# A change to a kernel

A Trainium2 kernel in raw Bass for eight cores. Each change is traced through the code before it is run; then its result is given, and at the end why.

## The inputs

The reference program's inputs, by name, type and shape, before any split over the cores:

~~~text
x: float32 [64, 256, 256]
ctx_1024: float32 [64, 120, 256]
mask_BxSxS2_bf1: bool [64, 256, 120]
g_xattn: float32 [1]
g_ffn: float32 [1]
L0_xattn_Wk: float32 [256, 256]
L0_xattn_bk: float32 [256]
L0_xattn_Wq: float32 [256, 256]
L0_xattn_bq: float32 [256]
L0_xattn_Wv: float32 [256, 256]
L0_xattn_bv: float32 [256]
L0_xattn_Wo: float32 [256, 256]
L0_xattn_bo: float32 [256]
L0_ffn_w_router: float32 [256, 16]
L0_ffn_w_fc: float32 [16, 256, 128]
L0_ffn_w_gate: float32 [16, 256, 128]
L0_ffn_w_proj: float32 [16, 128, 256]
~~~

## The kernel

This version passes the check below. Parts that the changes do not touch are left out, as marked.

~~~python
from contextlib import ExitStack
import numpy as np
import concourse.bass as bass
from concourse import mybir
F32 = mybir.dt.float32
F32R = mybir.dt.float32r
BF16 = mybir.dt.bfloat16
U8 = mybir.dt.uint8
U32 = mybir.dt.uint32
ACT = mybir.ActivationFunctionType
ALU = mybir.AluOpType
AX = mybir.AxisListType.X
CORES = 8
ROWS = 64
B, T, C, S2, H = ROWS // CORES, 256, 256, 120, 16
P = 128
HD = C // H
TT = T // P
CC = C // P
E, K, HE = 16, 2, 128
CAP = K * T // E
GB = 4
GROUPS = B // GB
QK = 4 * HD
HP = P // QK
NBLK = H // HP
SP2 = 128
MH = 8
BIG = float(2 ** 30)
EPS = 1e-5
SLOTS = E * CAP
QCH = SLOTS // P
EPC = P // CAP
LAST = B - 1
# ... lines 35 to 41 left out
        self.sem, self.names = sem, names
    def upto(self, name, n=0):
        return n * len(self.names) + self.names.index(name) + 1
def build(nc, x, ctx_in, mask, g_x, g_f, Wk, bk, Wq, bq, Wv, bv, Wo, bo, w_r, w_fc, w_gate, w_proj,
          c_ident, c_upper, c_causal, c_iota, c_first, c_shift, out):
    st = ExitStack()
    with st:
        def sb(name, shape, dt=F32):
            return st.enter_context(nc.sbuf_tensor(name, shape, dt))
        def sem(name):
            return st.enter_context(nc.semaphore(name))
        def steps(name, names):
            return Steps(sem(name), names.split())
        back_rows = sb("back_rows", [P, QCH * C])
        wo = back_rows[:, 0:CC * C].rearrange("p (c n) -> p c n", c=CC)
        wq, wkv = sb("wq", [P, 2, CC, C], F32R), sb("wkv", [P, 2, CC, 2 * C], F32R)
        wr = sb("wr", [P, CC, 2 * E])
        wg, wf = sb("wg", [P, E, CC, HE]), sb("wf", [P, E, CC, HE])
        wp = sb("wp", [P, E, C])
        biases = sb("biases", [P, QCH, C])
# ... lines 62 to 68 stand in the diff
        iota = sb("iota", [P, CAP])
        first = sb("first", [P, E])
        shift = sb("shift", [P, MH, S2], F32R)
        xin = sb("xin", [P, 2, TT, C])
        in_rows = sb("in_rows", [P, QCH * C])
        cin = in_rows[:, 0:2 * CC * S2].rearrange("p (n c k) -> p n c k", n=2, c=CC)
# ... lines 75 to 81 stand in the diff
        xn = turn_rows[:, 0]
        xnT = sb("xnT", [P, 2, CC, T], F32R)
        cT = sb("cT", [P, 2, CC, S2], F32R)
        yT = turn_rows[:, 1]
# ... lines 86 to 92 stand in the diff
        kf = in_rows[0:S2, 2 * CC * S2:2 * CC * S2 + C]
        kcat_all = sb("kcat", [P, H, 4, HD], F32R)
        kcat = kcat_all[0:S2]
        vext = sb("vext", [S2, 2, H, 2 * HD])
        rows_qy = sb("rows_qy", [P, 2, TT, C])
        qf, y = rows_qy[:, 0], rows_qy[:, 1]
        qcat = sb("qcat", [P, TT, H, 4, HD], F32R)
        qT = sb("qT", [P, NBLK, T], F32R)
        kbd = sb("kbd", [P, H, SP2], F32R)
# ... lines 102 to 104 left out
        rden = sb("rden", [P, TT, H])
        x1 = sb("x1", [P, B, TT, C])
# ... lines 107 to 109 left out
        xn2 = sb("xn2", [P, GB, TT, C])
        small = lambda n: sb(n, [P, TT, GB, E])
        prob, eq, p2, ohs, posd = (small(n) for n in "prob eq p2 ohs posd".split())
        glog = sb("glog", [P, GROUPS, TT, GB, E])
        pk, posc = small("pk"), small("posc")
        base = sb("base", [P, E])
        at, isum = sb("at", [P, TT, K, GB, E]), sb("isum", [P, TT, K, GB])
        idx = sb("idx", [P, GROUPS, TT, K, GB], U32)
        wk = sb("wk", [P, GROUPS, TT, K, GB])
        gm, gs, gr, wm1, m2, wm2 = (sb(n, [P, TT, GB]) for n in "gm gs gr wm1 m2 wm2".split())
        oh = sb("oh", [P, TT, K, GB, E], BF16)
        rk = sb("rk", [P, TT, K, GB, E])
        xh, xl = sb("xh", [P, GB, TT, C], F32R), sb("xl", [P, GB, TT, C], F32R)
        th = sb("th", [P, 2, 2, P])
        hid = sb("hid", [P, E, P])
        first_xnT = x1[:, LAST].rearrange("p t c -> p (t c)").rearrange("p (c t) -> p c t", c=CC)
        xe = work[:, :].rearrange("p (c e n) -> p c e n", c=CC, e=E)
        flat_rows = lambda a, n: a[:, :, :].rearrange("p a b -> p (a b)") if n == 2 else a[:, :, :, :].rearrange("p a b c -> p (a b c)")
        chunks = lambda a: a.rearrange("p (q c) -> p q c", q=QCH)
# ... lines 129 to 133 left out
        kbd_rows = flat_rows(kbd, 2)
# ... lines 135 to 146 left out
        ps = {f: [st.enter_context(nc.psum_tensor(f"ps_{f}{j}", [P, 512], F32)) for j in range(2)]
# ... lines 148 to 150 left out
        norm_bank = lambda b: ps["in"][0] if b < LAST else ps["out"][0]
# ... lines 152 to 154 left out
        ident_in, wk_in, wv_in, wq_in, bk_in, bq_in, bv_in = (sem(n) for n in "ident_in wk_in wv_in wq_in bk_in bq_in bv_in".split())
        causal_in, shift_in, gates_in, back_in, experts_in = (sem(n) for n in "causal_in shift_in gates_in back_in experts_in".split())
# ... lines 157 to 173 stand in the diff
        act_l = steps("act_l", "cT")
        act_a = steps("act_a", "xnT khi qhi0 kTa qT0a qT0b qT1a qT1b")
        pe_a = steps("pe_a", "xnT kv q kTa kTb qT0a qT0b qT1a qT1b")
        pe_b = steps("pe_b", " ".join(f"max{u}" for u in range(8)) + " shT0 shT1")
        dve_b = steps("dve_b", " ".join(f"max{u}" for u in range(8)))
# ... lines 179 to 209 left out
        staged_shift, staged_upper = work[:, 0:MH * S2], work[:, 1024:1024 + P]
# ... lines 211 to 216 left out
        CAUSAL = [(causal[:, :, :], c_causal)]
        SHIFT = [(staged_shift, c_shift)]
# ... lines 219 to 229 left out
        def _(sp):
# ... lines 231 to 240 left out
            sp.dma_start(xin[:, 0], x[0].rearrange("(t p) c -> p t c", p=P)).then_inc(x_in[0], 16)
# ... lines 242 to 245 left out
            sp.dma_start(msk[:, 0], mask[0].rearrange("(t p) k -> p t k", p=P)).then_inc(m_in[0], 16)
# ... lines 247 to 253 left out
            for m, entry in enumerate(EXPERTS):
                if m % 3 == 0:
                    sp.wait_ge(act_a.sem, act_a.upto("khi", m // 3 + 1))
# ... lines 257 to 266 left out
        def _(gp):
            def allowed(b):
                s = b % 2
# ... lines 270 to 276 stand in the diff
                nc.gpsimd.tensor_tensor(allow[:, :, :], allow[:, :, :], causal[:, :, :], ALU.mult).then_inc(gps_r.sem, 1)
            def mask_rows(b):
                s = b % 2
                gp.wait_ge(dve_r.sem, dve_r.upto("any", b))
# ... lines 281 to 295 stand in the diff
            def with_bias(b):
                s = b % 2
                gp.wait_ge(x_in[s], 16 * (b // 2 + 1))
                if b >= 2:
                    gp.wait_ge(dve_d.sem, dve_d.upto("x1", b - 2))
                nc.gpsimd.tensor_tensor(xb[:, s], xin[:, s], bob[:, :].unsqueeze(1).broadcast_to([P, TT, C]),
                                        ALU.add).then_inc(gps_x.sem, 1)
            def scale_out(b):
                gp.wait_ge(dve_d.sem, dve_d.upto("aggr", b))
                nc.gpsimd.tensor_tensor(veps2[:, :], mv2[:, :, 1], epst[:, :], ALU.add).then_inc(gps_d.sem, 1)
                gp.wait_ge(gps_d.sem, gps_d.upto("veps", b))
                nc.gpsimd.tensor_tensor(rstd2[:, :], veps2[:, :], power[:, :], ALU.pow).then_inc(gps_d.sem, 1)
            def low_half(b):
                gp.wait_ge(act_h.sem, act_h.upto("xh", b))
                nc.gpsimd.tensor_tensor(xl[:, b % GB], xn2[:, b % GB], xh[:, b % GB], ALU.subtract).then_inc(gps_h.sem, 1)
            def weigh(m):
                gp.wait_ge(dve_x.sem, dve_x.upto("take", m))
# ... lines 313 to 316 left out
            def gather(n):
                g, b, rows = n // GB, n % GB, gathered[n % ROWS_KEPT]
                gp.wait_ge(dve_t.sem, dve_t.upto("idx", g))
                gp.wait_ge(staged_out[n % STAGED], 16 * (n // STAGED + 1))
                if n >= ROWS_KEPT:
                    gp.wait_ge(dve_g.sem, dve_g.upto("fin", n - ROWS_KEPT))
                for t in range(TT):
                    for k in range(K):
                        nc.gpsimd.indirect_dma_start(rows[:, k, t, :], None, in_dram[n][:, :], bass.IndirectOffsetOnAxis(
                            ap=idx[:, g, t, k, b:b + 1], axis=0)).then_inc(rows_in[n % ROWS_KEPT], 16)
            def step(b):
# ... lines 328 to 333 stand in the diff
                    allowed(b + 2)
                if nxt:
                    with_bias(b + 1)
                if nxt2:
# ... lines 338 to 340 left out
                if nxt2:
                    mask_rows(b + 2)
                    low_context(b + 2)
            nc.gpsimd.memset(ones[:, :], 1.0).then_inc(gps_c.sem, 1)
            nc.gpsimd.memset(power[:, :], -0.5)
            nc.gpsimd.memset(epst[:, :], EPS).then_inc(gps_c.sem, 1)
            gp.wait_ge(gps_c.sem, gps_c.upto("scales"))
# ... lines 348 to 358 stand in the diff
            nc.gpsimd.tensor_tensor(wq[:, 1], staged_q, wq[:, 0], ALU.subtract).then_inc(gps_c.sem, 1)
            mask_rows(0)
            allowed(1)
            scale_in(1)
            gp.wait_ge(act_c.sem, act_c.upto("v_hi"))
            nc.gpsimd.tensor_tensor(wkv[:, 1, :, C:2 * C], staged_v, wkv[:, 0, :, C:2 * C], ALU.subtract).then_inc(gps_c.sem, 1)
            low_context(1)
            mask_rows(1)
            gp.wait_ge(dve_c.sem, dve_c.upto("tbo"))
# ... lines 368 to 374 left out
            gp.wait_ge(pe_m.sem, pe_m.upto(f"ds{GB - 1}{CC - 1}", GROUPS - 1))
            gather(1)
            weigh(1)
            gp.wait_ge(pe_m.sem, pe_m.upto("gf3", GROUPS - 1))
            gather(2)
            weigh(2)
            gp.wait_ge(pe_m.sem, pe_m.upto("gf7", GROUPS - 1))
            gather(3)
            gp.wait_ge(pe_o.sem, pe_o.upto("pj1", GATHERED + 1))
            gather(GB)
        @block.scalar
        def _(act):
            def load(n):
                s, b = n % 2, n - 2
                act.wait_ge(gps_x.sem, gps_x.upto("xb", b))
                act.dma_start(xin[:, s], x[n].rearrange("(t p) c -> p t c", p=P)).then_inc(x_in[s], 16)
                act.wait_ge(gps_r.sem, gps_r.upto("cast", b))
                act.dma_start(msk[:, s], mask[n].rearrange("(t p) k -> p t k", p=P)).then_inc(m_in[s], 16)
# ... lines 393 to 401 left out
            def split_context(b):
                act.wait_ge(c_in[b % 2], 16 * (b // 2 + 1))
# ... lines 404 to 409 stand in the diff
                               ps["in"][0][:, :].rearrange("p (c t) -> p c t", c=CC)).then_inc(act_a.sem, 1)
            def split_k(b):
                act.wait_ge(dve_a.sem, dve_a.upto("kf", b))
                nc.scalar.copy(kcat[:, :, 0:2, :], kf[:, :].rearrange("p (h d) -> p h d", h=H).unsqueeze(2)
                               .broadcast_to([S2, H, 2, HD])).then_inc(act_a.sem, 1)
            def split_q(b):
                act.wait_ge(dve_a.sem, dve_a.upto("qf", b))
                if b == 0:
                    act.wait_ge(dve_r.sem, dve_r.upto("row", 0))
                nc.scalar.activation(qcat[:, 0, :, 0:4:2, :], qf[:, 0, :].rearrange("p (h d) -> p h d", h=H)
                                     .unsqueeze(2).broadcast_to([P, H, 2, HD]), ACT.Copy,
                                     scale=qscale[:, b % 2, 0:1]).then_inc(act_a.sem, 1)
            def shifts(b):
                for f in range(H // MH):
                    act.wait_ge(pe_b.sem, pe_b.upto(f"shT{f}", b))
                    nc.scalar.copy(shiftT[:, f, :], ps["max"][f][:, 0:T]).then_inc(act_b.sem, 1)
# ... lines 426 to 430 left out
            def turn_k(b):
                act.wait_ge(pe_a.sem, pe_a.upto("kTa", b))
                blk = ps["score"][0][:, 0:4 * S2].rearrange("p (g k) -> p g k", g=4)
                nc.scalar.copy(kbd[0:QK, 0:8:2, 0:S2], blk[0:QK])
                nc.scalar.copy(kbd[QK:P, 1:8:2, 0:S2], blk[QK:P]).then_inc(act_a.sem, 1)
            def turn_q(b, t):
                for f in range(2):
                    act.wait_ge(pe_a.sem, pe_a.upto(f"qT{t}{'ab'[f]}", b))
                    nc.scalar.copy(qT[:, 4 * f:4 * f + 4, t * P:(t + 1) * P],
                                   ps["in"][f][:, :].rearrange("p (g t) -> p g t", g=4)).then_inc(act_a.sem, 1)
# ... lines 441 to 466 left out
            def gates(g):
                for u in range(E // 2):
# ... lines 469 to 472 left out
                    nc.scalar.activation(th[:, u % 2], gate, ACT.Tanh, scale=0.5).then_inc(act_m.sem, 1)
# ... lines 474 to 488 left out
            def outputs(n):
# ... lines 490 to 492 left out
                for f in range(2):
                    act.wait_ge(pe_o.sem, pe_o.upto(f"pj{f}", n))
                    nc.scalar.copy(dst[:, 2 * f:2 * f + 2, :], ps["out"][f][:, :]
                                   .rearrange("p (q c) -> p q c", q=2)).then_inc(act_o.sem, 1)
            def step(b):
# ... lines 498 to 506 stand in the diff
                    high_half(b - 2)
                if nxt:
                    split_k(b + 1)
# ... lines 510 to 533 left out
                if nxt:
                    turn_q(b + 1, 0)
                if cur:
                    values(b, 1)
# ... lines 538 to 548 stand in the diff
            nc.scalar.copy(wkv[:, 0, :, 0:C], staged_k).then_inc(act_c.sem, 1)
            act.wait_ge(wq_in, 16)
            nc.scalar.copy(wq[:, 0], staged_q).then_inc(act_c.sem, 1)
            split_q(0)
            act.wait_ge(gps_c.sem, gps_c.upto("zeros"))
# ... lines 554 to 559 stand in the diff
            act.wait_ge(gates_in, 16 * len(GATES))
            nc.scalar.activation(tg_x[:, :], tg_x[:, :], ACT.Tanh)
            nc.scalar.activation(tg_f[:, :], tg_f[:, :], ACT.Tanh).then_inc(act_c.sem, 1)
            for b in range(B + 1):
                step(b)
            gates(0)
# ... lines 566 to 580 left out
        def _(dve):
            V = nc.vector
            heads = lambda a: a.rearrange("p (h d) -> p h d", h=H)
# ... lines 584 to 592 left out
            def normed(src, mv_, rs_, dst):
                for t in range(TT):
                    ins = V.tensor_scalar(dst[:, t, :], src[:, t, :], mv_[:, t, 0:1], rs_[:, t:t + 1],
                                          ALU.subtract, ALU.mult)
# ... lines 597 to 625 stand in the diff
                                ALU.subtract).then_inc(dve_a.sem, 1)
# ... lines 627 to 637 stand in the diff
                    dve.wait_ge(pe_first.sem, pe_first.upto("v"))
# ... lines 639 to 648 stand in the diff
                dve.wait_ge(pe_a.sem, pe_a.upto("q", b))
                V.tensor_tensor(qf[:, :, :], ps["in"][1][:, :].rearrange("p (t c) -> p t c", t=TT),
                                bqb[:, :].unsqueeze(1).broadcast_to([P, TT, C]), ALU.add).then_inc(dve_a.sem, 1)
            def split_q(b):
                dve.wait_ge(dve_r.sem, dve_r.upto("row", b))
                scale = qscale[:, b % 2, 1:2]
                dve.wait_ge(dve_a.sem, dve_a.upto("qf", b))
                V.tensor_scalar(qcat[:, 1, :, 0:4:2, :], heads(qf[:, 1, :]).unsqueeze(2).broadcast_to([P, H, 2, HD]),
                                scale, None, ALU.mult).then_inc(dve_a.sem, 1)
                for t in range(TT):
                    if t:
                        dve.wait_ge(dve_a.sem, dve_a.upto("qhi1", b))
                    else:
                        dve.wait_ge(act_a.sem, act_a.upto("qhi0", b))
# ... lines 663 to 665 left out
                    ins.then_inc(dve_a.sem, 1)
            def turn_k(b):
                dve.wait_ge(pe_a.sem, pe_a.upto("kTb", b))
                blk = ps["score"][1][:, 0:4 * S2].rearrange("p (g k) -> p g k", g=4)
                V.tensor_copy(kbd[0:QK, 8:16:2, 0:S2], blk[0:QK])
                V.tensor_copy(kbd[QK:P, 9:16:2, 0:S2], blk[QK:P]).then_inc(dve_k.sem, 1)
            def heads_normed(b):
                yh = [bank[:, :].rearrange("p (h d) -> p h d", h=H) for bank in ps["out"]]
                for t in range(TT):
                    dve.wait_ge(pe_d.sem, pe_d.upto(f"yn{t}", b))
                    V.reciprocal(rden[:, t, :], yh[t][:, :, HD]).then_inc(dve_d.sem, 1)
# ... lines 677 to 688 left out
                dve.wait_ge(dve_d.sem, dve_d.upto("aggr", b))
                dve.wait_ge(gps_d.sem, gps_d.upto("rstd", b))
                if b >= GB:
                    dve.wait_ge(gps_h.sem, gps_h.upto("xl", b - GB))
# ... lines 693 to 701 left out
            def choose_first(g):
                dve.wait_ge(dve_gl.sem, dve_gl.upto("glog", g))
                V.tensor_reduce(gm[:, :, :], glog[:, g], AX, ALU.max).then_inc(dve_t.sem, 1)
                dve.wait_ge(dve_t.sem, dve_t.upto("gm", g))
                V.tensor_tensor(glog[:, g], glog[:, g], per_e(gm), ALU.subtract).then_inc(dve_t.sem, 1)
                dve.wait_ge(dve_t.sem, dve_t.upto("sub", g))
                V.scalar_tensor_tensor(rows_of(eq[:, :, :, :]), rows_of(glog[:, g]), 0.0, early, ALU.is_equal,
                                       ALU.mult).then_inc(dve_t.sem, 1)
                dve.wait_ge(dve_t.sem, dve_t.upto("sc1", g))
                V.tensor_reduce(wm1[:, :, :], eq[:, :, :, :], AX, ALU.max).then_inc(dve_t.sem, 1)
                dve.wait_ge(dve_t.sem, dve_t.upto("wm1", g))
                V.tensor_tensor(oh[:, :, 0], eq[:, :, :, :], per_e(wm1), ALU.is_equal).then_inc(dve_t.sem, 1)
            def choose_second(g):
                dve.wait_ge(dve_t.sem, dve_t.upto("oh1", g))
                dve.wait_ge(act_t.sem, act_t.upto("gex", g))
                V.scalar_tensor_tensor(tiles_of(p2[:, :, :, :]), tiles_of(oh[:, :, 0]), -2.0, tiles_of(prob[:, :, :, :]),
                                       ALU.mult, ALU.add).then_inc(dve_t.sem, 1)
                dve.wait_ge(dve_t.sem, dve_t.upto("p2", g))
                V.tensor_reduce(m2[:, :, :], p2[:, :, :, :], AX, ALU.max).then_inc(dve_t.sem, 1)
# ... lines 721 to 723 left out
                V.tensor_tensor(rows_of(eq[:, :, :, :]), rows_of(eq[:, :, :, :]), early, ALU.mult).then_inc(dve_t.sem, 1)
                dve.wait_ge(dve_t.sem, dve_t.upto("sc2", g))
                V.tensor_reduce(wm2[:, :, :], eq[:, :, :, :], AX, ALU.max).then_inc(dve_t.sem, 1)
                dve.wait_ge(dve_t.sem, dve_t.upto("wm2", g))
                V.tensor_tensor(oh[:, :, 1], eq[:, :, :, :], per_e(wm2), ALU.is_equal).then_inc(dve_t.sem, 1)
                V.tensor_reduce(gs[:, :, :], prob[:, :, :, :], AX, ALU.add).then_inc(dve_t.sem, 1)
            def positions(g):
                dve.wait_ge(pe_t.sem, pe_t.upto("rk", g))
                flat = lambda a: a.rearrange("p t k b e -> p (t k b e)")
                V.tensor_tensor(flat(rk[:, :, :, :, :]), flat(oh[:, :, :, :, :]), rank_bank[g][:, 0:TT * K * GB * E],
                                ALU.mult).then_inc(dve_t.sem, 1)
                dve.wait_ge(dve_t.sem, dve_t.upto("rk", g))
                V.tensor_tensor(posd[:, :, :, :], rk[:, :, 0], rk[:, :, 1], ALU.add).then_inc(dve_t.sem, 1)
# ... lines 737 to 741 left out
            def indices(g):
                rows = lambda a: a.rearrange("p t k b e -> p (t k b) e")
                V.tensor_tensor(rows(at[:, :, :, :, :]), rows(oh[:, :, :, :, :]),
                                base[:, :].unsqueeze(1).broadcast_to([P, TT * K * GB, E]), ALU.mult).then_inc(dve_t.sem, 1)
                flat = lambda a: a.rearrange("p t k b e -> p (t k b e)")
                dve.wait_ge(dve_t.sem, dve_t.upto("at", g))
                V.scalar_tensor_tensor(flat(at[:, :, :, :, :]), flat(rk[:, :, :, :, :]), float(CAP), flat(at[:, :, :, :, :]),
                                       ALU.min, ALU.add).then_inc(dve_t.sem, 1)
                dve.wait_ge(dve_t.sem, dve_t.upto("slot", g))
                V.tensor_reduce(isum[:, :, :, :].rearrange("p t k b -> p (t k b)"), rows(at[:, :, :, :, :]), AX,
                                ALU.add).then_inc(dve_t.sem, 1)
                dve.wait_ge(dve_t.sem, dve_t.upto("sum", g))
                V.tensor_copy(idx[:, g], isum[:, :, :, :]).then_inc(dve_t.sem, 1)
                V.tensor_scalar(wk[:, g, :, 0], gr[:, :, :], tg_f[:, 0:1], None, ALU.mult).then_inc(dve_t.sem, 1)
                V.scalar_tensor_tensor(wk[:, g, :, 1], gr[:, :, :], tg_f[:, 0:1], m2[:, :, :], ALU.mult,
                                       ALU.mult).then_inc(dve_t.sem, 1)
            def weights():
                g = GROUPS - 1
                V.tensor_tensor(ohs[:, :, :, :], oh[:, :, 0], oh[:, :, 1], ALU.add).then_inc(dve_w.sem, 1)
                V.tensor_tensor(prob[:, :, :, :], prob[:, :, :, :], per_e(gr), ALU.mult).then_inc(dve_w.sem, 1)
                dve.wait_ge(dve_w.sem, dve_w.upto("prob"))
                V.tensor_tensor(pk[:, :, :, :], prob[:, :, :, :], ohs[:, :, :, :], ALU.mult).then_inc(dve_w.sem, 1)
# ... lines 764 to 780 left out
                dve.wait_ge(gps_h.sem, gps_h.upto("xl", LAST))
# ... lines 782 to 798 left out
            def low_weights(m):
                for f in range(2):
                    dve.wait_ge(act_w.sem, act_w.upto(f"cT{f}", m))
                    hi, lo = (half[:, 2 * f:2 * f + 2, :] for half in combT[m])
                    V.tensor_tensor(lo, ps["max"][f][:, :].rearrange("p (q t) -> p q t", q=2), hi,
                                    ALU.subtract).then_inc(dve_l.sem, 1)
            def low_outputs(m):
                for f in range(2):
                    dve.wait_ge(act_o.sem, act_o.upto(f"oe{f}", GATHERED + m))
                    hi, lo = (half[:, 2 * f:2 * f + 2, :] for half in oe[m])
                    V.tensor_tensor(lo, ps["out"][f][:, :].rearrange("p (q c) -> p q c", q=2), hi,
                                    ALU.subtract).then_inc(dve_o.sem, 1)
            def add_rows(n):
                rows = gathered[n % ROWS_KEPT]
                dve.wait_ge(rows_in[n % ROWS_KEPT], 16 * TT * K * (n // ROWS_KEPT + 1))
# ... lines 814 to 820 left out
            def final(m):
                n = GATHERED + m
                dve.wait_ge(pe_c.sem, pe_c.upto("cl", m))
                V.scalar_tensor_tensor(x1[:, n], collect_banks[m][:, :].rearrange("p (t c) -> p t c", t=TT),
                                       tg_f[:, 0:1], x1[:, n], ALU.mult, ALU.add).then_inc(dve_f.sem, 1)
            def tables():
                dve.wait_ge(back_in, 16 * len(BACK))
                V.tensor_scalar(base[:, :], first[:, :], -float(CAP), float(E * CAP - 1), ALU.mult, ALU.add)
            def gated_bias():
                dve.wait_ge(gates_in, 16 * len(GATES))
# ... lines 831 to 836 stand in the diff
                    maxima(b, (0, 1))
                if nxt:
                    low_inputs(b + 1)
# ... lines 840 to 845 stand in the diff
                    heads_normed(b - 1)
                if nxt:
                    bias_k(b + 1)
                    bias_v(b + 1)
# ... lines 850 to 857 stand in the diff
                    bias_q(b + 1)
                if nxt2:
# ... lines 860 to 862 left out
                if nxt:
                    split_q(b + 1)
                if nxt2:
                    moments_in(b + 2)
                if b == LAST:
                    positions(0)
                    for e in range(2):
                        dispatch(0, e)
                if nxt:
# ... lines 872 to 879 stand in the diff
                    choose_first(0)
                if b == GB + 2:
# ... lines 882 to 900 stand in the diff
            step(B)
            dispatch(0, 2)
            dispatch(0, 3)
            slots_filled(0)
            residual(LAST)
            norm_again(LAST)
# ... lines 907 to 946 left out
        def _(pe):
            mm, tr = nc.tensor.matmul, nc.tensor.transpose
# ... lines 949 to 952 left out
            def turn_inputs(b):
                in0 = ps["in"][0]
                if b == 0:
                    pe.wait_ge(c_in[0], 16)
                    pe.wait_ge(wk_in, 16)
                    project_first(staged_k, 0).then_inc(pe_first.sem, 1)
# ... lines 959 to 965 stand in the diff
                ins.then_inc(pe_a.sem, 1)
            def keep_warm(n):
                for _ in range(n):
                    mm(ps["max"][0][:, :].rearrange("p (a b) -> p a b", b=P), ones[:, :],
                       ones[:, :].unsqueeze(1).broadcast_to([P, 4, P]), start=True, stop=True)
            THREE = ((0, 0), (1, 0), (0, 1))
            def project_kv(b):
                pe.wait_ge(gps_l.sem, gps_l.upto("cl", b - 1))
                pe.wait_ge(dve_a.sem, dve_a.upto("xl", b))
# ... lines 975 to 977 left out
                ins.then_inc(pe_a.sem, 1)
            def project_q(b, t):
                pe.wait_ge(dve_a.sem, dve_a.upto("xl", b))
                pairs = [(c, x, w) for x, w in THREE for c in range(CC)]
                for n, (c, x, w) in enumerate(pairs):
                    ins = mm(ps["in"][1][:, t * C:(t + 1) * C], xnT[:, x, c, t * P:(t + 1) * P], wq[:, w, c, :],
                             start=n == 0, stop=n == len(pairs) - 1)
                if t == TT - 1:
# ... lines 986 to 992 stand in the diff
                    for g in range(4):
                        ins = tr(ps["score"][f][:, g * S2:(g + 1) * S2].bitcast(F32R),
                                 flat(kcat[:, :, :, :])[:, (4 * f + g) * P:(4 * f + g + 1) * P], ident_r[0:S2, 0:S2])
                    ins.then_inc(pe_a.sem, 1)
            def turn_q(b, t):
                pe.wait_ge(dve_a.sem, dve_a.upto(f"qlo{t}", b))
                if b:
                    pe.wait_ge(dve_v.sem, dve_v.upto("v", b))
                for f in range(2):
                    if t:
                        pe.wait_ge(act_a.sem, act_a.upto(f"qT0{'ab'[f]}", b))
                    elif f == 0 and b >= 2:
                        pe.wait_ge(act_d.sem, act_d.upto("x2T", b - 2))
                    for g in range(4):
                        ins = tr(ps["in"][f][:, g * P:(g + 1) * P].bitcast(F32R),
                                 flat(qcat[:, t])[:, (4 * f + g) * P:(4 * f + g + 1) * P], ident_r[:, :])
# ... lines 1009 to 1015 stand in the diff
                    bank = ps["max"][u % 2]
                    if quad == 0:
                        pe.wait_ge(act_a.sem, act_a.upto(f"qT{t}b", b))
                    if u >= 2:
# ... lines 1020 to 1031 stand in the diff
                    pe.wait_ge(dve_b.sem, dve_b.upto("max7", b))
                    for t in range(TT):
                        ins = tr(ps["max"][f][:, t * P:(t + 1) * P].bitcast(F32R), shiftq[:, b % 2, t, f, :], ident_r[:, :])
                    ins.then_inc(pe_b.sem, 1)
            def scores(b, units):
                for u in units:
                    bank = score_banks[u % 4]
                    if u >= 4:
                        pe.wait_ge(act_s.sem, act_s.upto(f"e{u - 4}", b))
# ... lines 1041 to 1047 stand in the diff
                        mm(dst, kbd[:, h, 0:S2], qT[:, u, :], start=True, stop=False)
                        ins = mm(dst, shift[:, h % MH, :], shiftT[:, h // MH, :], start=False, stop=True)
                    ins.then_inc(pe_s.sem, 1)
            def values(b, f):
                for g in (2 * f, 2 * f + 1):
                    bank = ps["out"][f]
# ... lines 1054 to 1118 left out
                pe.wait_ge(gps_h.sem, gps_h.upto("xl", g * GB + b))
# ... lines 1120 to 1191 left out
            def step(b):
                prev, nxt = b >= 1, b + 1 < B
# ... lines 1194 to 1235 left out
            pe.wait_ge(act_a.sem, act_a.upto("xnT", 0))
# ... lines 1237 to 1289 left out
def _constants():
    n = np.arange(P)
    shift = np.zeros((P, MH, S2), np.float32)
# ... lines 1293 to 1322 left out
~~~

## The check

Each version is built for the chip and then run in the instruction-level simulator with its race detector on. The run must end, and the outputs must be finite and agree with the reference within bounds. A version can fail by a data race, a semaphore race, a deadlock, NaN or inf, wrong values, a read of memory that it has not written, or a refusal by the build. The simulator fills memory that was never written with NaN and refuses most reads of bytes that still belong to an earlier tile.

## Change 1, to the kernel above

~~~diff
--- before.py
+++ after.py
@@ -62,7 +62,6 @@
         bqb, bkb, bvb, bob = (biases[:, j] for j in range(QCH))
         tg_x, tg_f = sb("tg_x", [P, 1]), sb("tg_f", [P, 1])
         ident, ident_r = sb("ident", [P, P]), sb("ident_r", [P, P], F32R)
-        bigident = sb("bigident", [P, P], BF16)
         upper = sb("upper", [P, P], BF16)
         ones = sb("ones", [P, P], BF16)
         causal, allow = (back_rows[:, CC * C + j * TT * S2:CC * C + (j + 1) * TT * S2].rearrange("p (t k) -> p t k", t=TT) for j in range(2))
@@ -75,7 +74,7 @@
         msk = sb("msk", [P, 2, TT, S2], U8)
         stat = sb("stat", [P, TT, 6])
         mv = sb("mv", [P, TT, 2])
-        rstd = sb("rstd", [P, TT])
+        rstd, less = sb("rstd", [P, TT]), sb("less", [P, TT])
         veps, veps2, power, epst = (sb(n, [P, TT]) for n in ("veps", "veps2", "power", "epst"))
         held, held_act, held_gp = sb("held", [P, 1]), sb("held_act", [P, 1]), sb("held_gp", [P, TT])
         turn_rows = sb("turn_rows", [P, K, TT, C])
@@ -86,7 +85,7 @@
         lgT = sb("lgT", [P, T])
         anyk = sb("anyk", [P, 2, TT])
         qscale = sb("qscale", [P, 2, TT])
-        maskneg = sb("maskneg", [P, 2, TT, SP2], BF16)
+        masked = sb("masked", [P, S2])
         shiftq = sb("shiftq", [P, 2, TT, H // MH, P], F32R)
         shiftT = sb("shiftT", [P, H // MH, T], F32R)
         xb = sb("xb", [P, 2, TT, C])
@@ -157,17 +156,18 @@
         x_in, c_in, m_in = ([sem(f"{n}{j}") for j in range(2)] for n in ("x_in", "c_in", "m_in"))
         staged_out, rows_in = ([sem(f"{n}{j}") for j in range(m)] for n, m in (("staged_out", STAGED), ("rows_in", ROWS_KEPT)))
         out_done = sem("out_done")
-        dve_c = steps("dve_c", "idents tbo")
-        act_c = steps("act_c", "k_hi q_hi v_hi gates shift")
+        dve_c = steps("dve_c", "idents causal tbo shift")
+        act_c = steps("act_c", "k_hi q_hi v_hi gates")
         gps_c = steps("gps_c", "ones scales zeros k_lo q_lo v_lo")
         pe_first = steps("pe_first", "k v")
-        gps_r = steps("gps_r", "cast allow maskneg")
-        gps_a = steps("gps_a", "veps rstd")
+        gps_r = steps("gps_r", "cast allow mask")
+        gps_a = steps("gps_a", "veps rstd less")
         gps_x = steps("gps_x", "xb")
         gps_d = steps("gps_d", "veps rstd")
         dve_r = steps("dve_r", "any row")
         dve_n = steps("dve_n", "stats aggr")
-        dve_a = steps("dve_a", "xn xl kf klo qf qhi1 qlo0 qlo1")
+        dve_a = steps("dve_a", "xl kf qf qhi1 qlo0 qlo1")
+        gps_k, act_n = steps("gps_k", "klo"), steps("act_n", "xn")
         dve_k = steps("dve_k", "kTb")
         dve_v = steps("dve_v", "v")
         gps_l = steps("gps_l", "cl")
@@ -270,7 +270,7 @@
                 gp.wait_ge(m_in[s], 16 * (b // 2 + 1))
                 if b >= 1:
                     gp.wait_ge(dve_r.sem, dve_r.upto("any", b - 1))
-                    gp.wait_ge(gps_r.sem, gps_r.upto("maskneg", b - 1))
+                    gp.wait_ge(gps_r.sem, gps_r.upto("mask", b - 1))
                 nc.gpsimd.tensor_tensor(held_gp[:, :], epst[:, :], power[:, :], ALU.mult)
                 nc.gpsimd.tensor_copy(allow[:, :, :], msk[:, s]).then_inc(gps_r.sem, 1)
                 gp.wait_ge(gps_r.sem, gps_r.upto("cast", b))
@@ -281,15 +281,22 @@
                 if b >= 2:
                     gp.wait_ge(pe_b.sem, pe_b.upto("shT1", b - 2))
                 has = anyk[:, s].unsqueeze(2).broadcast_to([P, TT, S2])
-                nc.gpsimd.tensor_tensor(maskneg[:, s, :, 0:S2], allow[:, :, :], has, ALU.subtract)
                 for f in range(H // MH):
                     last = nc.gpsimd.tensor_tensor(shiftq[:, s, :, f, MH:P], allow[:, :, :], has, ALU.subtract)
                 last.then_inc(gps_r.sem, 1)
             def scale_in(b):
                 gp.wait_ge(dve_n.sem, dve_n.upto("aggr", b))
+                if b:
+                    gp.wait_ge(act_n.sem, act_n.upto("xn", b - 1))
                 nc.gpsimd.tensor_tensor(veps[:, :], mv[:, :, 1], epst[:, :], ALU.add).then_inc(gps_a.sem, 1)
                 gp.wait_ge(gps_a.sem, gps_a.upto("veps", b))
                 nc.gpsimd.tensor_tensor(rstd[:, :], veps[:, :], power[:, :], ALU.pow).then_inc(gps_a.sem, 1)
+                gp.wait_ge(gps_a.sem, gps_a.upto("rstd", b))
+                nc.gpsimd.scalar_tensor_tensor(less[:, :], mv[:, :, 0], -1.0, rstd[:, :], ALU.mult, ALU.mult).then_inc(gps_a.sem, 1)
+            def low_keys(b):
+                gp.wait_ge(act_a.sem, act_a.upto("khi", b))
+                nc.gpsimd.tensor_tensor(kcat[:, :, 2:4, :], kf[:, :].rearrange("p (h d) -> p h d", h=H).unsqueeze(2)
+                                        .broadcast_to([S2, H, 2, HD]), kcat[:, :, 0:2, :], ALU.subtract).then_inc(gps_k.sem, 1)
             def low_context(b):
                 gp.wait_ge(act_l.sem, act_l.upto("cT", b - 1))
                 nc.gpsimd.tensor_tensor(cT[:, 1], cin[:, b % 2], cT[:, 0], ALU.subtract).then_inc(gps_l.sem, 1)
@@ -328,6 +335,8 @@
                 prev, nxt, nxt2 = b >= 1, b + 1 < B, b + 2 < B
                 if nxt2 and b != 1:
                     allowed(b + 2)
+                if nxt:
+                    low_keys(b + 1)
                 if prev:
                     scale_out(b - 1)
                 if nxt2 and b == 1:
@@ -348,11 +357,11 @@
             nc.gpsimd.memset(vext[:, :, :, HD + 1:2 * HD], 0.0)
             nc.gpsimd.memset(vext[:, :, :, HD:HD + 1], 1.0)
             nc.gpsimd.memset(wr[:, :, E:2 * E], 0.0)
-            nc.gpsimd.memset(kbd[:, :, :].bitcast(F32), 0.0)
-            nc.gpsimd.memset(maskneg[:, :, :, S2:SP2], -1.0).then_inc(gps_c.sem, 1)
+            nc.gpsimd.memset(kbd[:, :, :].bitcast(F32), 0.0).then_inc(gps_c.sem, 1)
             scale_in(0)
-            gp.wait_ge(causal_in, 16 * len(CAUSAL))
+            gp.wait_ge(dve_c.sem, dve_c.upto("causal"))
             allowed(0)
+            low_keys(0)
             gp.wait_ge(act_c.sem, act_c.upto("k_hi"))
             nc.gpsimd.tensor_tensor(wkv[:, 1, :, 0:C], staged_k, wkv[:, 0, :, 0:C], ALU.subtract).then_inc(gps_c.sem, 1)
             gp.wait_ge(act_c.sem, act_c.upto("q_hi"))
@@ -404,6 +413,14 @@
                 if b >= 2:
                     act.wait_ge(pe_a.sem, pe_a.upto("kv", b - 1))
                 nc.scalar.copy(cT[:, 0], cin[:, b % 2]).then_inc(act_l.sem, 1)
+            def norm_in(b):
+                act.wait_ge(gps_a.sem, gps_a.upto("less", b))
+                if b:
+                    act.wait_ge(pe_a.sem, pe_a.upto("xnT", b - 1))
+                for t in range(TT):
+                    ins = nc.scalar.activation(xn[:, t, :], xin[:, b % 2, t, :], ACT.Identity, bias=less[:, t:t + 1],
+                                               scale=rstd[:, t:t + 1])
+                ins.then_inc(act_n.sem, 1)
             def inputs_turned(b):
                 act.wait_ge(pe_a.sem, pe_a.upto("xnT", b))
                 nc.scalar.copy(xnT[:, 0] if b else first_xnT,
@@ -498,9 +515,7 @@
                 prev, cur, nxt = b >= 1, b < B, b + 1 < B
                 if nxt:
                     inputs_turned(b + 1)
-                if b == 0:
-                    act.wait_ge(shift_in, 16 * len(SHIFT))
-                    nc.scalar.copy(shift[:, :, :], staged_shift.rearrange("p (j k) -> p j k", j=MH)).then_inc(act_c.sem, 1)
+                    act.wait_ge(act_n.sem, act_n.upto("xn", b))
                 if b + 2 < B:
                     load(b + 2)
                 if 2 <= b < GB + 2:
@@ -538,11 +553,13 @@
                 if nxt:
                     turn_q(b + 1, 1)
                 if b + 2 < B:
+                    norm_in(b + 2)
                     split_context(b + 2)
                 if b == GB + 1:
                     exponentials(0)
             act.wait_ge(gps_c.sem, gps_c.upto("scales"))
             nc.scalar.activation(held_act[:, :], power[:, 0:1], ACT.Copy)
+            norm_in(0)
             inputs_turned(0)
             split_k(0)
             act.wait_ge(wk_in, 16)
@@ -554,6 +571,7 @@
             turn_k(0)
             for t in range(TT):
                 turn_q(0, t)
+            norm_in(1)
             act.wait_ge(wv_in, 16)
             nc.scalar.copy(wkv[:, 0, :, C:2 * C], staged_v).then_inc(act_c.sem, 1)
             split_context(1)
@@ -597,29 +615,30 @@
                 return ins
             def moments_in(b):
                 dve.wait_ge(x_in[b % 2], 16 * (b // 2 + 1))
+                if b:
+                    dve.wait_ge(gps_a.sem, gps_a.upto("less", b - 1))
                 moments(b, xin[:, b % 2], stat, mv, dve_n)
-            def norm_in(b):
-                dve.wait_ge(dve_n.sem, dve_n.upto("aggr", b))
-                dve.wait_ge(gps_a.sem, gps_a.upto("rstd", b))
-                if b >= 1:
-                    dve.wait_ge(pe_a.sem, pe_a.upto("xnT", b - 1))
-                normed(xin[:, b % 2], mv, rstd, xn).then_inc(dve_a.sem, 1 if b else 2)
             def rows(b):
                 s = b % 2
                 dve.wait_ge(gps_r.sem, gps_r.upto("allow", b))
                 if b >= 2:
-                    dve.wait_ge(gps_r.sem, gps_r.upto("maskneg", b - 2))
+                    dve.wait_ge(gps_r.sem, gps_r.upto("mask", b - 2))
                 V.tensor_reduce(anyk[:, s], allow[:, :, :], AX, ALU.max).then_inc(dve_r.sem, 1)
                 dve.wait_ge(dve_r.sem, dve_r.upto("any", b))
-                V.tensor_scalar(qscale[:, s], anyk[:, s], HD ** -0.5, None, ALU.mult).then_inc(dve_r.sem, 1)
+                V.tensor_scalar(qscale[:, s], anyk[:, s], HD ** -0.5 / BIG, None, ALU.mult).then_inc(dve_r.sem, 1)
             def maxima(b, units):
                 s = b % 2
                 for u in units:
                     t, quad = divmod(u, 4)
                     dve.wait_ge(pe_b.sem, pe_b.upto(f"max{u}", b))
-                    V.tensor_reduce(shiftq[:, s, t, quad // 2, 4 * (quad % 2):4 * (quad % 2) + 4],
-                                    ps["max"][u % 2][:, :].rearrange("p (h k) -> p h k", h=4)[:, :, 0:S2],
-                                    AX, ALU.max).then_inc(dve_b.sem, 1)
+                    if u == 0:
+                        dve.wait_ge(gps_r.sem, gps_r.upto("mask", b))
+                    for j in range(4):
+                        h = 4 * (quad % 2) + j
+                        ins = V.tensor_tensor_reduce(masked[:, :], ps["max"][u % 2][:, j * SP2:j * SP2 + S2],
+                                                     shiftq[:, s, t, quad // 2, MH:P].bitcast(F32), 1.0, -3.0e38, ALU.add, ALU.max,
+                                                     shiftq[:, s, t, quad // 2, h:h + 1])
+                    ins.then_inc(dve_b.sem, 1)
             def low_inputs(b):
                 dve.wait_ge(act_a.sem, act_a.upto("xnT", b))
                 V.tensor_tensor(xnT[:, 1], ps["in"][0][:, :].rearrange("p (c t) -> p c t", c=CC), xnT[:, 0],
@@ -627,11 +646,12 @@
             def bias_k(b):
                 if b:
                     dve.wait_ge(pe_a.sem, pe_a.upto("kv", b))
+                    dve.wait_ge(gps_k.sem, gps_k.upto("klo", b - 1))
                 else:
                     dve.wait_ge(bk_in, 16)
                     dve.wait_ge(pe_first.sem, pe_first.upto("k"))
                 bank = ps["in"][0] if b else ps["out"][0]
-                V.tensor_tensor(kf[:, :], bank[0:S2, 0:C], bkb[0:S2, :], ALU.add).then_inc(dve_a.sem, 1)
+                V.tensor_tensor(kf[:, :], bank[0:S2, 0:C], bkb[0:S2, :], ALU.add).then_inc(dve_a.sem, 1 if b else 2)
             def bias_v(b):
                 if b == 0:
                     dve.wait_ge(bv_in, 16)
@@ -639,10 +659,6 @@
                 bank = ps["in"][0] if b else ps["out"][1]
                 V.tensor_tensor(vext[:, b % 2, :, 0:HD], heads(bank[0:S2, C:2 * C]), heads(bvb[0:S2, :]),
                                 ALU.add).then_inc(dve_v.sem, 1)
-            def split_k(b):
-                dve.wait_ge(act_a.sem, act_a.upto("khi", b))
-                V.tensor_tensor(kcat[:, :, 2:4, :], heads(kf[:, :]).unsqueeze(2).broadcast_to([S2, H, 2, HD]),
-                                kcat[:, :, 0:2, :], ALU.subtract).then_inc(dve_a.sem, 1)
             def bias_q(b):
                 if b == 0:
                     dve.wait_ge(bq_in, 16)
@@ -831,6 +847,10 @@
                 V.tensor_copy(upper[:, :], staged_upper)
                 dve.wait_ge(act_c.sem, act_c.upto("gates"))
                 V.tensor_scalar(bob[:, :], bob[:, :], tg_x[:, 0:1], None, ALU.mult).then_inc(dve_c.sem, 1)
+            def steps_of_shift():
+                dve.wait_ge(shift_in, 16 * len(SHIFT))
+                V.tensor_scalar(shift[:, :, :], staged_shift.rearrange("p (j k) -> p j k", j=MH), 1.0, None,
+                                ALU.min).then_inc(dve_c.sem, 1)
             def step(b):
                 prev, cur, nxt, nxt2 = b >= 1, b < B, b + 1 < B, b + 2 < B
                 if cur:
@@ -840,6 +860,7 @@
                 if b == 0:
                     rows(1)
                     gated_bias()
+                    steps_of_shift()
                 if cur:
                     maxima(b, (2, 3))
                 if prev:
@@ -850,8 +871,6 @@
                 if cur:
                     maxima(b, (4, 5))
                     maxima(b, (6, 7))
-                if nxt:
-                    split_k(b + 1)
                 if prev and cur:
                     residual(b - 1)
                 if nxt:
@@ -872,8 +891,6 @@
                     turn_k(b + 1)
                 if b == GB:
                     logits(0)
-                if nxt2:
-                    norm_in(b + 2)
                 if b == 0:
                     tables()
                 if b == GB + 1:
@@ -882,19 +899,17 @@
                     choose_second(0)
             dve.wait_ge(gps_c.sem, gps_c.upto("scales"))
             moments_in(0)
-            norm_in(0)
             dve.wait_ge(ident_in, 16 * len(IDENT))
-            V.tensor_copy(ident_r[:, :], ident[:, :])
-            V.tensor_scalar(bigident[:, :], ident[:, :], BIG, None, ALU.mult).then_inc(dve_c.sem, 1)
+            V.tensor_copy(ident_r[:, :], ident[:, :]).then_inc(dve_c.sem, 1)
+            dve.wait_ge(causal_in, 16 * len(CAUSAL))
+            V.tensor_scalar(causal, causal, BIG, None, ALU.mult).then_inc(dve_c.sem, 1)
             bias_k(0)
-            split_k(0)
             bias_q(0)
             rows(0)
             split_q(0)
             dve.wait_ge(gps_c.sem, gps_c.upto("zeros"))
             turn_k(0)
             moments_in(1)
-            norm_in(1)
             bias_v(0)
             for b in range(B):
                 step(b)
@@ -959,7 +974,7 @@
                     pe.wait_ge(ident_in, 16 * len(IDENT))
                 else:
                     pe.wait_ge(act_a.sem, act_a.upto("qT1a", b - 1))
-                pe.wait_ge(dve_a.sem, dve_a.upto("xn", b))
+                pe.wait_ge(act_n.sem, act_n.upto("xn", b))
                 for c in range(CC):
                     for t in range(TT):
                         ins = tr(in0[:, c * T + t * P:c * T + (t + 1) * P], xn[:, t, c * P:(c + 1) * P], ident[:, :])
@@ -986,7 +1001,7 @@
                     ins.then_inc(pe_a.sem, 1)
             flat = lambda a: a.rearrange("p h r d -> p (h r d)")
             def turn_k(b):
-                pe.wait_ge(dve_a.sem, dve_a.upto("klo", b))
+                pe.wait_ge(gps_k.sem, gps_k.upto("klo", b))
                 for f in range(2):
                     if b >= 1:
                         pe.wait_ge(act_s.sem, act_s.upto(f"e{4 + f}", b - 1))
@@ -1009,7 +1024,6 @@
                     ins.then_inc(pe_a.sem, 1)
             def maxima(b, units):
                 s = b % 2
-                pe.wait_ge(gps_r.sem, gps_r.upto("maskneg", b))
                 pe.wait_ge(dve_k.sem, dve_k.upto("kTb", b))
                 for u in units:
                     t, quad = divmod(u, 4)
@@ -1020,12 +1034,10 @@
                         pe.wait_ge(dve_b.sem, dve_b.upto(f"max{u - 2}", b))
                     elif b >= 1:
                         pe.wait_ge(act_s.sem, act_s.upto(f"e{6 + u}", b - 1))
-                    mm(bank[:, :].rearrange("p (h k) -> p h k", h=4), bigident[:, :],
-                       maskneg[:, s, t, :].unsqueeze(1).broadcast_to([P, 4, SP2]), start=True, stop=False)
                     for p in range(2):
                         g = 2 * quad + p
                         ins = mm(bank[:, p * 2 * SP2:(p + 1) * 2 * SP2], qT[:, g, t * P:(t + 1) * P],
-                                 kbd[:, HP * g:HP * (g + 1), :].rearrange("p h k -> p (h k)"), start=False, stop=p == 1)
+                                 kbd[:, HP * g:HP * (g + 1), :].rearrange("p h k -> p (h k)"), start=True, stop=True)
                     ins.then_inc(pe_b.sem, 1)
             def shifts(b):
                 for f in range(H // MH):
@@ -1041,7 +1053,7 @@
                     if u == 0:
                         pe.wait_ge(act_b.sem, act_b.upto("shT1", b))
                     if b == 0 and u == 0:
-                        pe.wait_ge(act_c.sem, act_c.upto("shift"))
+                        pe.wait_ge(dve_c.sem, dve_c.upto("shift"))
                     for p in range(2):
                         h = 2 * u + p
                         dst = bank[0:S2, p * T:(p + 1) * T]
~~~

### Trace

1. Hunks in order.
- Buffers: `bigident` and `maskneg` go; `less` [P,2] and `masked` [P,120] come.
- Semaphores: `dve_c` becomes idents/causal/tbo/shift; `act_c` loses shift; `gps_a` gains less; `dve_a` loses xn and klo; `gps_k` and `act_n` are new; `maskneg` is renamed `mask`.
- GpSimd: the mask write is cut to `shiftq`; `scale_in` computes `less`; `low_keys` is new; the "zeros" increment moves to the `kbd` memset; `allowed(0)` waits for the scaled causal.
- ScalarE: `norm_in` arrives; the shift copy leaves; a wait on xn(b) precedes `load`.
- VectorE: `norm_in` and `split_k` leave; `maxima` becomes four `tensor_tensor_reduce`; causal is scaled by BIG; `qscale` is divided by BIG; `steps_of_shift` is new.
- TensorE: the mask matmul leaves; four waits are renamed or removed.

2. Space. Removed: 128·2 = 256 B and 2·2·128·2 = 1024 B per partition. Added: 8 B and 480 B. Use falls, and two more semaphores are a small growth.

3. `dve_a` counts. Six names. Batch 0 has no `low_inputs`, so `bias_k(0)` does `then_inc(dve_a.sem, 1 if b else 2)`, reaching 2 = upto("kf",0). Then qf 3, qhi1 4, qlo0 5, qlo1 6. Batch 1: xl 7, kf 8, qf 9. A wait on xl(0)=1 is now met only by kf(0), which needs `pe_first` "k", issued by TensorE before the transposes of xn(0). No cycle follows.

4. Other counts. `dve_c`: ident copy 1, causal 2, `gated_bias` 3, `steps_of_shift` 4, in the code's order. `gps_a`: three increments per `scale_in`. `gps_r`: cast, allow, mask, as before. `gps_c` zeros stays third, and the kbd memset follows the vext and wr memsets.

5. Mask arithmetic. Causal becomes {0, 2^30}, so allow and anyk are {0, 2^30} and allow − has is {0, −2^30}. `HD ** -0.5 / BIG` times anyk restores 0.25 or 0 exactly. Do the scores still get the right mask? `c_shift` is filled in unprinted lines. Formerly the mask rows held 0/−1 and `bigident` applied BIG for the maxima, so the score matmul needs a BIG entry there; `ALU.min` with 1.0 turns it into 1 and leaves −1 and 0 alone. The product is again −2^30, representable exactly. That the entry is BIG is an inference from the old data flow.

6. Maxima. `start=True, stop=True` twice in one bank: the second start clears the bits of the whole bank, while the data of columns 0–255 stays, as the Trainium skill's PSUM page states. Neither half accumulates now, so nothing is lost. The reduce reads columns j·128 to j·128+119, so padding is excluded. One PSUM input and one SBUF input; the rule of at most one PSUM tensor input holds. A row with nothing allowed has q = 0 and mask 0: maximum 0, as before.

7. Is the mask half of `shiftq` ready? VectorE waits at `u == 0` on `upto("mask", b)`. TensorE's removed mask wait covered the transposes in `shifts`; those wait on max7(b), which follows that VectorE wait. Overwriting slot s in batch b waits on shT1(b−2), after all readers. Maximum columns 0–7 and mask columns 8–127 are disjoint.

8. `masked` is written by 32 successive reduces per batch with no wait between them. Nothing reads it. Can the writes cross? All come from the one VectorE queue, which is strict FIFO, and the VectorE page says the next operation does not start until the pipe empties. That page warns that the drain does not protect a read after a write; no such read exists here. Quadrants are equal too: every operand starts at partition 0, so the early-start case does not arise.

9. Normalisation on ScalarE. `less` = −mean·rstd, so Identity with scale and bias gives (x−mean)·rstd. RAW: `norm_in` waits on less(b), and GpSimd waits for rstd(b) before computing it. WAR on rstd and less: `scale_in` waits on xn(b−1). WAR on mv: `moments_in` waits on less(b−1). WAR on xn: wait on pe_a xnT(b−1). WAR on xin: `load(b+2)` follows `act.wait_ge(act_n.sem, act_n.upto("xn", b))`; moments(b) and less(b) precede xn(b).

10. Low keys. `low_keys(b)` waits on khi(b), which implies kf(b). Is kcat free of the previous transposes? kf(b) waits on kv(b), after kTb(b−1) in TensorE order, and matmuls complete in order. kf is overwritten only after klo(b−1). TensorE `turn_k` waits on klo(b).

11. TensorE lost the VectorE xn wait in `turn_inputs`. It also ordered `bias_v(b−1)`, a reader of `ps["in"][0]`. The path remains: qT1a(b−1) follows `turn_q(b−1)`, which waits on v(b−1) for b−1 ≥ 1; batch 0 uses the out banks for k and v.

12. Deadlock in the prologue. VectorE: moments 0, ident, causal, bias_k(0). GpSimd: less 0, then causal, allowed(0), low_keys(0). ScalarE: xn 0, xnT 0, khi 0. khi 0 needs kf 0, which needs the first projection. Then k_lo and q_lo, q, qf, rows(0), mask 0, allowed(1). scale_in(1) needs moments 1, after VectorE `turn_k(0)`, which needs klo 0: already done. ScalarE `norm_in(1)` then gets less 1, and v_hi follows, which GpSimd awaits later.

13. Loop, b=3. GpSimd low_keys(4) needs khi 4, from kf 4, from kv 4, which needs context 4's low half (end of GpSimd step 2) and xn 4 (end of ScalarE step 2). less 5 needs moments 5, late in VectorE step 3, and xn 4. Nothing points back. At b=1 `allowed(3)` follows low_keys(2) and scale_out(0), both fed by VectorE work before its rows(3) site as far as printed; lines 860–862 are left out. Last: b=7 has no nxt, so neither `low_keys` nor `norm_in` runs.

14. `steps_of_shift` reads staged bytes in `work`. The first scores wait on dve_c "shift", so anything ScalarE derives from the scores follows the read. The shift DMA's issue lines are unseen; the new wait is no earlier than ScalarE's old one at step 0.

15. Legality. `less` uses `nc.gpsimd.scalar_tensor_tensor` on SBUF only; the Trainium skill does not say whether GpSimd takes this form. `low_keys` stays in SBUF. Activation takes per-partition scale and bias. The accumulator column is F32R, the same tensor the old reduce wrote.

16. Weighing: no fault was found. The riskiest new access is the VectorE read of the GpSimd-written mask in `shiftq`, closed by `dve.wait_ge(gps_r.sem, gps_r.upto("mask", b))`. Residual doubt lies in the repeated `masked` writes, the GpSimd instruction form and unprinted waits. The forecast is a pass.

Verdict before the run: it passes the check (chance of passing: 71 in 100).

### Result

The version was refused by the build.

~~~text
ValueError: I-139: Engine Pool is invalid for TensorScalarPtr instruction. Must be DVE. A scalar_tensor_tensor runs only on the Vector engine (DVE), and the compiler refuses the program. Use nc.vector.scalar_tensor_tensor
  line 1332, in kernel: build(nc, *args, out)
  line 266, in build: @block.gpsimd
  line 361, in _: scale_in(0)
  line 295, in scale_in: nc.gpsimd.scalar_tensor_tensor(less[:, :], mv[:, :, 0], -1.0, rstd[:, :], ALU.mult, ALU.mult).then_inc(gps_a.sem, 1)
~~~

## Trying a fix

The build stops at the first `scale_in(0)` in the GpSimd block. Change 1 computes `less` there with `nc.gpsimd.scalar_tensor_tensor`, and the message says that this instruction, TensorScalarPtr, runs only on the Vector engine. Lines 1332, 266, 361 and 295 are the call chain down to that instruction; step 15 left its legality open. The repair must supply −mean·rstd in a form that GpSimd takes. `tensor_tensor` with `ALU.mult` is already used there, so a constant tile of −1 gives −mean first, ahead of the `veps` increment, and a second product with `rstd` finishes it. This leaves `less` on GpSimd, with three increments of `gps_a` per batch as its waits expect. Moving it to VectorE would need a new handshake. No other printed GpSimd line uses the refused form.

~~~diff
--- before.py
+++ after.py
@@ -75,5 +75,5 @@
         stat = sb("stat", [P, TT, 6])
         mv = sb("mv", [P, TT, 2])
-        rstd, less = sb("rstd", [P, TT]), sb("less", [P, TT])
+        rstd, less, minus = sb("rstd", [P, TT]), sb("less", [P, TT]), sb("minus", [P, TT])
         veps, veps2, power, epst = (sb(n, [P, TT]) for n in ("veps", "veps2", "power", "epst"))
         held, held_act, held_gp = sb("held", [P, 1]), sb("held_act", [P, 1]), sb("held_gp", [P, TT])
@@ -289,9 +289,10 @@
                 if b:
                     gp.wait_ge(act_n.sem, act_n.upto("xn", b - 1))
+                nc.gpsimd.tensor_tensor(less[:, :], mv[:, :, 0], minus[:, :], ALU.mult)
                 nc.gpsimd.tensor_tensor(veps[:, :], mv[:, :, 1], epst[:, :], ALU.add).then_inc(gps_a.sem, 1)
                 gp.wait_ge(gps_a.sem, gps_a.upto("veps", b))
                 nc.gpsimd.tensor_tensor(rstd[:, :], veps[:, :], power[:, :], ALU.pow).then_inc(gps_a.sem, 1)
                 gp.wait_ge(gps_a.sem, gps_a.upto("rstd", b))
-                nc.gpsimd.scalar_tensor_tensor(less[:, :], mv[:, :, 0], -1.0, rstd[:, :], ALU.mult, ALU.mult).then_inc(gps_a.sem, 1)
+                nc.gpsimd.tensor_tensor(less[:, :], less[:, :], rstd[:, :], ALU.mult).then_inc(gps_a.sem, 1)
             def low_keys(b):
                 gp.wait_ge(act_a.sem, act_a.upto("khi", b))
@@ -353,4 +354,5 @@
             nc.gpsimd.memset(ones[:, :], 1.0).then_inc(gps_c.sem, 1)
             nc.gpsimd.memset(power[:, :], -0.5)
+            nc.gpsimd.memset(minus[:, :], -1.0)
             nc.gpsimd.memset(epst[:, :], EPS).then_inc(gps_c.sem, 1)
             gp.wait_ge(gps_c.sem, gps_c.upto("scales"))
~~~

Both products use a form already built on GpSimd. The xn(b−1) wait precedes the first write of `less`; the `veps` and `rstd` waits precede its reading, and "scales" covers the new memset. Counts stay, and 8 bytes per partition are well inside what the change freed. The refusal may hide a later one, since the ScalarE and VectorE blocks follow: `tensor_tensor_reduce` and the repeated `masked` writes are the main doubts. A pass is somewhat likelier than not. Chance of passing: 62 in 100.

The patched version failed with a data race.

~~~text
RaceCondition: Single-core race (core 0)
WRITE(masked) without proper synchronization with prior op WRITE(masked) which is DVE instruction #25, but this WRITE is only synchronized with DVE instructions through #20.
Prior Instruction I-1143 : DVE TENSOR_TENSOR_REDUCE_ADD_MAX wait:S[gps_r]>=3 out=[dt.float32@masked_set:[[120, 128], [1, 120]], dt.float32r@shiftq_set:[[1024, 128], [1, 1]]] in=[dt.float32@ps_max0_set:[[512, 128], [1, 120]], dt.float32@shiftq_set+8:[[1024, 128], [1, 120]], -300000000000000000000000000000000000000, 1] isa_opcode=174 verify=True op_name=TENSOR_TENSOR_REDUCE_ADD_MAX rd1_en=True subdim=0 shape=CustomDveShape.TTSS imm2=0.0 row=1 perf_max=0 stateful=False 
[cut]
~~~

### A second try, on top of the first

The first fault is gone: the program built and ran, and a race that the refusal had hidden shows. The message names two writes of `masked`. The prior one, I-1143, is DVE instruction #25, a reduce on `ps_max0` in VectorE's `maxima`; the later write is synchronised only through #20. Change 1 lets every `tensor_tensor_reduce` write the same 120 columns, and `dve_b` is raised only after the fourth, so nothing orders reduce j+1 after reduce j. Step 8 trusted the queue and the pipe drain, which the detector does not take as an order between two writes. Each reduce needs an increment and a wait on the one before it, across units and batches too. Four `dve_b` steps per unit, the last still called `max{u}`, supply this; separate columns per reduce would cost more space.

~~~diff
--- before.py
+++ after.py
@@ -176,5 +176,5 @@
         pe_a = steps("pe_a", "xnT kv q kTa kTb qT0a qT0b qT1a qT1b")
         pe_b = steps("pe_b", " ".join(f"max{u}" for u in range(8)) + " shT0 shT1")
-        dve_b = steps("dve_b", " ".join(f"max{u}" for u in range(8)))
+        dve_b = steps("dve_b", " ".join(f"part{u}0 part{u}1 part{u}2 max{u}" for u in range(8)))
         act_b = steps("act_b", "shT0 shT1")
         pe_s = steps("pe_s", " ".join(f"s{u}" for u in range(8)))
@@ -638,8 +638,14 @@
                     for j in range(4):
                         h = 4 * (quad % 2) + j
+                        if j:
+                            dve.wait_ge(dve_b.sem, dve_b.upto(f"part{u}{j - 1}", b))
+                        elif u:
+                            dve.wait_ge(dve_b.sem, dve_b.upto(f"max{u - 1}", b))
+                        elif b:
+                            dve.wait_ge(dve_b.sem, dve_b.upto("max7", b - 1))
                         ins = V.tensor_tensor_reduce(masked[:, :], ps["max"][u % 2][:, j * SP2:j * SP2 + S2],
                                                      shiftq[:, s, t, quad // 2, MH:P].bitcast(F32), 1.0, -3.0e38, ALU.add, ALU.max,
                                                      shiftq[:, s, t, quad // 2, h:h + 1])
-                    ins.then_inc(dve_b.sem, 1)
+                        ins.then_inc(dve_b.sem, 1)
             def low_inputs(b):
                 dve.wait_ge(act_a.sem, act_a.upto("xnT", b))
~~~

Every write of `masked` now waits for the previous one. Names and increments agree at 32 per batch, and waits by name on `max{u}` still mean the fourth reduce of a unit. The new waits look only backwards in the same queue, so they add no cycle, and no space is used. The remaining risk is a further race or a value error behind this one, or a left-out line that counts `dve_b` by number. Chance of passing: 73 in 100.

The patched version passed the check.

The run confirms both repairs together: the build accepts the two products, and no race on `masked` remains in the check, though the patched version was not run on a chip. The first repair removes the refusal. The second puts the missing order between the writes of `masked`, but nothing reads those bytes, so it changes no value that the kernel uses and answers only the detector's report. "across units and batches too" goes too far: `pe_b` "max0" of a batch already follows `max7` of the one before, through the shifts, scores and `e6`, so the `elif b:` wait adds no order.

## Why change 1 failed

The first rule comes from the build's message: a `scalar_tensor_tensor` belongs on VectorE, wherever its operands lie. Before the change GpSimd stopped at `rstd`, and VectorE's `normed` took mean and `rstd` in a `tensor_scalar`, so the product was never formed on GpSimd.

The second rule comes from the race report. Under this check, two VectorE writes of the same bytes need an order that a wait or an explicit drain supplies, even though both stand in one queue and even where nothing reads the bytes. The old `maxima` issued one `tensor_reduce` per unit, straight into its own columns of `shiftq`, and had no shared scratch tile. The change brought in `masked`. Within a unit the four reduces had no wait between them, and for units 2 to 7 the wait on `pe_b` for unit u reaches back only to the reduces of unit u−2. The values of the maxima do not pass through `masked`, so this report concerns the order of the writes and shows no wrong output.

On a chip. The build refuses this version, so no program exists and nothing reaches a chip.

The trace in hindsight. Step 15 reached the line that the build refused, but checked only that the operands lie in SBUF. Step 16 kept the form as residual doubt, yet the forecast was still a pass. Legality of the operation on its engine was thus left open.

The printed code gave a warning. Every other printed `scalar_tensor_tensor` is called on `V`, that is `nc.vector`, while the other two-input arithmetic printed on `nc.gpsimd` is `tensor_tensor`. The passing kernel was therefore no evidence for the form on Pool.

Step 8 asked the right question and answered it wrongly for this check. It took queue order and the drain as enough because nothing reads `masked`, but the detector wants two writes ordered as well. Its "no wait between them" holds only within a unit: each unit begins with a wait on `pe_b`, which for units 2 to 7 orders it after the unit two before, though not after the last one. Its remark on quadrants is also backwards: under the VectorE page's model an instruction is held when start quadrants differ, so equal quadrants leave the next instruction free to start early. The first try's run reported this race, and the patched version passed once each reduce waited for the one before.

To carry over. When a change puts an instruction form on an engine where the printed code never uses it, check that the engine accepts that form, apart from checking memories and dtypes. On GpSimd, `scalar_tensor_tensor` is refused by the build even with all operands in SBUF. Under this check, a scratch tile that successive VectorE instructions overwrite also needs a wait or an explicit drain that orders the writes, the wait directly or through another engine, even if nothing reads it.
